# A change to a kernel

A Trainium2 kernel in Tile for eight cores. Each change is traced through the code before it is run; then its result is given, and at the end why.

## The inputs

From the reference program:

~~~python
kernel_name = 'mk_macaron_d1_jaxref_r8_7181f5'
~~~

The reference program's inputs, by name, type and shape, before any split over the cores:

~~~text
L0_attn_x: bfloat16 [8, 512, 128]
L0_attn_W_q: bfloat16 [128, 128]
L0_attn_W_k: bfloat16 [128, 128]
L0_attn_W_v: bfloat16 [128, 128]
L0_attn_W_o: bfloat16 [128, 128]
L0_ffn_ln1_g: bfloat16 [128]
L0_ffn_ln1_b: bfloat16 [128]
L0_ffn_Wqkv: bfloat16 [128, 384]
L0_ffn_bqkv: bfloat16 [384]
L0_ffn_Wo: bfloat16 [128, 128]
L0_ffn_bo: bfloat16 [128]
L0_ffn_ln2_g: bfloat16 [128]
L0_ffn_ln2_b: bfloat16 [128]
L0_ffn_gate_w: bfloat16 [128, 8]
L0_ffn_W1: bfloat16 [8, 128, 512]
L0_ffn_b1: bfloat16 [8, 512]
L0_ffn_W2: bfloat16 [8, 512, 128]
L0_ffn_b2: bfloat16 [8, 128]
L0_ffn_rW1: bfloat16 [128, 512]
L0_ffn_rb1: bfloat16 [512]
L0_ffn_rW2: bfloat16 [512, 128]
L0_ffn_rb2: bfloat16 [128]
L0_ffn_coef_w: bfloat16 [128, 2]
L0_ffn_coef_b: bfloat16 [2]
~~~

## The kernel

This version passes the check below.

~~~python
import math
import numpy as np
import concourse.bass as bass
from concourse import mybir
BF = mybir.dt.bfloat16
F32 = mybir.dt.float32
F16 = mybir.dt.float16
F32R = mybir.dt.float32r
AF = mybir.ActivationFunctionType
ALU = mybir.AluOpType
AX = mybir.AxisListType
PSUM = bass.MemoryType.PSUM
ACT = mybir.EngineType.Activation
PE = mybir.EngineType.PE
NT, H, E, EPS = 4, 16, 8, 1e-5
SCALE = 1.0 / math.sqrt(8.0)
ORDER = (8, 0, 1, 2, 3, 4, 5, 6, 7)
def input_shard_spec():
    return {"L0_attn_x": (("core_a", "core_b", "hbm"), None, None)}
def _rope_tables():
    pos = np.arange(512, dtype=np.float32)[:, None]
    fr = np.exp(-math.log(10000.0) * np.arange(0, 8, 2, dtype=np.float32) / 8).astype(np.float32)
    ang = (pos * fr).astype(np.float32)
    c, s = np.cos(ang).astype(np.float32), np.sin(ang).astype(np.float32)
    C = np.repeat(c, 2, axis=1)
    S = np.stack([-s, s], -1).reshape(512, 8)
    f = lambda a: a.reshape(128, NT, 8)
    return np.stack([f(C), f(S)], 1)
def kernel(tc, ins, outs):
    nc = tc.nc
    P = "L0_ffn_"
    V, G, A, T = nc.vector, nc.gpsimd, nc.scalar, nc.tensor
    out = outs[0]
    eye = np.eye(128, dtype=np.float32)
    rope_d = nc.inline_tensor(_rope_tables(), name="rope_tab")
    tab_d = nc.inline_tensor(np.ascontiguousarray(np.stack([eye, eye - np.float32(1 / 128)], 1)), name="eye_tab")
    def row(ap):
        return ap.rearrange("(a d) -> a d", a=1)
    def col(ap):
        return ap.rearrange("(d a) -> d a", a=1)
    with tc.tile_pool(name="cst", bufs=1) as cst, tc.tile_pool(name="wk", bufs=2) as wk, \
            tc.tile_pool(name="big", bufs=1) as big, tc.tile_pool(name="pp", bufs=8) as pp, tc.tile_pool(name="pr", bufs=8) as pr, \
            tc.tile_pool(name="ring", bufs=3, space=PSUM) as ring, tc.tile_pool(name="op", bufs=1, space=PSUM) as op, \
            tc.tile_pool(name="sd", bufs=1, space=PSUM) as sd:
        def ps(dt=F32, shape=None):
            return ring.tile(shape or [128, 2, 512], dt, name="ring")
        def ot():
            return op.tile([128, 512], F32, name="o")
        def side(dt=F32):
            return sd.tile([128, 512 if dt == F32 else 1024], dt, name="side")[:]
        xb = [cst.tile([128, 2, 128], BF, name="xb%d" % h) for h in range(2)]
        xr = ins["L0_attn_x"][0].rearrange("(p t) d -> p t d", p=128)
        for h in range(2):
            nc.sync.dma_start(xb[h][:], xr[:, 2 * h:2 * h + 2, :])
        tab = cst.tile([128, 2, 128], F32, name="tab")
        nc.scalar.dma_start(tab[:], tab_d[:])
        idf, imj = tab[:, 0, :], tab[:, 1, :]
        gbb = cst.tile([128, 4], BF, name="gbb")
        nc.scalar.dma_start(gbb[:, 0:1], col(ins[P + "ln1_g"][:]))
        nc.scalar.dma_start(gbb[:, 2:3], col(ins[P + "ln1_b"][:]))
        wqkv = cst.tile([128, 384], BF, name="wqkv")
        nc.sync.dma_start(wqkv[:], ins[P + "Wqkv"][:, :])
        bqkv = cst.tile([1, 384], BF, name="bqkv")
        nc.scalar.dma_start(bqkv[:], row(ins[P + "bqkv"][:]))
        nc.sync.dma_start(gbb[:, 1:2], col(ins[P + "ln2_g"][:]))
        nc.sync.dma_start(gbb[:, 3:4], col(ins[P + "ln2_b"][:]))
        b1r = cst.tile([128, 9, 512], BF, name="b1r")
        w1 = cst.tile([128, 9, 512], BF, name="w1")
        w2 = cst.tile([128, 9, 4, 128], BF, name="w2")
        nc.sync.dma_start(w1[:, 8, :], ins[P + "rW1"][:, :])
        for e0 in range(0, 8, 4):
            nc.sync.dma_start(w1[:, e0:e0 + 4, :], ins[P + "W1"][e0:e0 + 4].rearrange("e d f -> d e f"))
        nc.sync.dma_start(b1r[:, 8, :], row(ins[P + "rb1"][:]).to_broadcast([128, 512]))
        nc.sync.dma_start(b1r[:, 0:8, :], ins[P + "b1"][:, :].rearrange("(a e) f -> a e f", a=1).to_broadcast([128, 8, 512]))
        wo = cst.tile([128, 128], BF, name="wo")
        nc.sync.dma_start(wo[:], ins[P + "Wo"][:, :])
        bo = cst.tile([128, 128], BF, name="bo")
        G.memset(bo[:], 0.0)
        nc.sync.dma_start(bo[0:1, :], row(ins[P + "bo"][:]))
        gcw = cst.tile([128, 10], BF, name="gcw")
        nc.sync.dma_start(gcw[:, 0:8], ins[P + "gate_w"][:, :])
        nc.sync.dma_start(gcw[:, 8:10], ins[P + "coef_w"][:, :])
        gcb = cst.tile([1, 10], BF, name="gcb")
        V.memset(gcb[:], 0.0)
        nc.sync.dma_start(gcb[:, 8:10], row(ins[P + "coef_b"][:]))
        nc.sync.dma_start(w2[:, 8], ins[P + "rW2"][:, :].rearrange("(t f) d -> f t d", f=128))
        for e0 in range(0, 8, 4):
            nc.sync.dma_start(w2[:, e0:e0 + 4].rearrange("f e t d -> f (e t) d"),
                              ins[P + "W2"][e0:e0 + 4].rearrange("e (t f) d -> f (e t) d", f=128))
        b2 = cst.tile([128, 128], BF, name="b2")
        rb2 = cst.tile([128, 128], BF, name="rb2")
        G.memset(b2[:], 0.0)
        G.memset(rb2[:], 0.0)
        nc.sync.dma_start(b2[0:8, :], ins[P + "b2"][:, :])
        nc.sync.dma_start(rb2[0:1, :], row(ins[P + "rb2"][:]))
        rope = cst.tile([128, 2, NT, 8], F32, name="rope")
        nc.sync.dma_start(rope[:], rope_d[:])
        wat = cst.tile([128, 4, 128], BF, name="wat")
        for i, n in enumerate(("W_q", "W_k", "W_v", "W_o")):
            nc.sync.dma_start(wat[:, i, :], ins["L0_attn_" + n][:, :])
        mhalf = cst.tile([128, 4], F32, name="mhalf")
        V.memset(mhalf[:], -0.5)
        ohs = [cst.tile([128, 2, 128], F16, name="ohs%d" % h) for h in range(2)]
        for h in range(2):
            G.memset(ohs[h][:], 0.0)
        ones = cst.tile([128, 128], F16, name="ones")
        V.memset(ones[:], 1.0)
        onei = cst.tile([1, 128], F16, name="onei")
        V.memset(onei[:], 1.0 / 128)
        N = [[cst.tile([128, 2, H, 32], F16, name="N%d%d" % (h, t)) for t in range(2)] for h in range(2)]
        VA = [cst.tile([128, 2, H, 16], F16, name="VA%d" % h) for h in range(2)]
        VF = [cst.tile([128, 2, H, 32], F32R, name="VF%d" % h) for h in range(2)]
        for h, W in ((0, V), (1, G)):
            for t in range(2):
                W.memset(N[h][t][:, :, :, 24:32], 0.0)
                W.memset(N[h][t][:, 1, :, 24:25], 1.0)
            W.memset(VF[h][:].bitcast(F32), 0.0)
            W.memset(VF[h][:, :, 0:H:2, 8:9].bitcast(F32), 1.0)
            W.memset(VF[h][:, :, 1:H:2, 24:25].bitcast(F32), 1.0)
        onec = cst.tile([128, 1], F32, name="onec")
        V.memset(onec[:], 1.0)
        flag = cst.tile([128, 6, 32], F32, name="flag")
        def flat(a):
            return a.rearrange("p t d -> p (t d)")
        def ln_a(x, m, a, nm="bnmv"):
            mv = wk.tile([128, 2, 2], F32, name=nm)
            for t in range(2):
                st = wk.tile([128, 6], F32, name="bnst")
                V.bn_stats(st[:], x[:, t, :])
                V.bn_aggr(mv[:, t, :], st[:])
            return mv, rsq(mv, m, a, "a")
        def rsq(mv, m, a, nm):
            v = wk.tile([128, 2], F32, name="rsv" + nm)
            r = wk.tile([128, 2], F32, name="rsr" + nm)
            V.tensor_scalar(v[:], mv[:, :, 1], m, a, ALU.mult, ALU.add)
            G.tensor_tensor(r[:], v[:], mhalf[:, 0:2], op=ALU.pow)
            return r
        def x_hat(x, mv, xh):
            r = rsq(mv, 1.0, EPS, "b")
            for t in range(2):
                G.tensor_scalar(xh[:, t, :], x[:, t, :], mv[:, t, 0:1], r[:, t:t + 1], ALU.subtract, ALU.mult)
        def ln_b(x, mr):
            mv, r = mr
            y = wk.tile([128, 2, 128], F32, name="nrm")
            for t in range(2):
                V.tensor_scalar(y[:, t, :], x[:, t, :], mv[:, t, 0:1], r[:, t:t + 1], ALU.subtract, ALU.mult)
            return y
        def run(g):
            for _ in g:
                pass
        class Side:
            def __init__(self, *gens, skip=0):
                self.gens, self.skip = list(gens), skip
            def step(self):
                if self.skip:
                    self.skip -= 1
                    return None
                while self.gens:
                    try:
                        return next(self.gens[0])
                    except StopIteration:
                        self.gens.pop(0)
                return None
            def flush(self):
                while self.gens:
                    run(self.gens.pop(0))
        def hilo(y, off, tag, al=None):
            p = (al or side)()[:, 0:256]
            for t in range(2):
                last = T.transpose(p[:, 128 * t:128 * t + 128], y[:, t, :], idf)
            hi = wk.tile([128, 256], F16, name="hi" + tag)
            lo = wk.tile([128, 256], F16, name="lo" + tag)
            V.tensor_scalar(hi[:], p[:, 0:256], off, None, ALU.add)
            V.scalar_tensor_tensor(lo[:], p[:, 0:256], off, hi[:], ALU.add, ALU.subtract)
            return hi, lo, last.ins
        pool_last = []
        def build(p, h, t, ff, act, safe):
            nb = N[h][t]
            q3 = p[:, 0:256].rearrange("p (h d) -> p h d", d=8)
            v3 = p[:, 256:384].rearrange("p (h d) -> p h d", d=8)
            if not ff:
                m1 = wk.tile([128, 32, 8], F32, name="rm1")
                m2 = wk.tile([128, 32, 8], F32, name="rm2")
                tt = 2 * h + t
                V.tensor_tensor(m1[:], q3, rope[:, 0, tt:tt + 1, :].to_broadcast([128, 32, 8]), op=ALU.mult)
                s4 = q3.rearrange("p h (i two) -> p h i two", two=2)
                m4 = m2[:].rearrange("p h (i two) -> p h i two", two=2)
                r4 = rope[:, 1, tt:tt + 1, :].rearrange("p a (i two) -> p a i two", two=2)
                for z in range(2):
                    V.tensor_tensor(m4[:, :, :, z], s4[:, :, :, 1 - z], r4[:, :, :, z].to_broadcast([128, 32, 4]), op=ALU.mult)
                V.tensor_tensor(m1[:], m1[:], m2[:], op=ALU.add)
                q3 = m1[:]
            nall = nb[:].rearrange("p s h c -> p (s h) c")
            if not (act and t == 1 and ff):
                V.tensor_copy(nall[:, :, 0:8], q3)
            G.tensor_copy(nb[:, 0, :, 8:16], nb[:, 0, :, 0:8])
            pool_last.append(G.tensor_copy(nb[:, 1, :, 16:24], nb[:, 1, :, 0:8]).ins)
            if not safe:
                sq = wk.tile([128, H, 8], F32, name="sq")
                cc = wk.tile([128, H], F32, name="cc")
                V.scalar_tensor_tensor(sq[:], nb[:, 0, :, 0:8], -0.5 if ff else -0.35, nb[:, 0, :, 0:8], ALU.mult, ALU.mult)
            V.tensor_tensor(nb[:, 0, :, 16:24], q3[:, 0:16, :], nb[:, 0, :, 0:8], op=ALU.subtract)
            if not safe:
                V.tensor_reduce(cc[:], sq[:], axis=AX.X, op=ALU.add)
            V.tensor_tensor(nb[:, 1, :, 8:16], q3[:, 16:32, :], nb[:, 1, :, 0:8], op=ALU.subtract)
            if safe:
                V.memset(nb[:, 0, :, 24:25], 0.0)
            else:
                V.tensor_copy(nb[:, 0, :, 24], cc[:])
            cp = (lambda o, i: A.activation(o, i, AF.Copy)) if act else V.tensor_copy
            if ff and not safe:
                cp(VF[h][:, t, 0:H:2, 0:8], v3[:, 0:H:2, :])
                cp(VF[h][:, t, 1:H:2, 16:24], v3[:, 1:H:2, :])
            else:
                cp(VA[h][:, t, :, 0:8], v3)
        def prep(x, h, kind, xh, wts, act, r1, out, mid=None, safe=False, pm=None):
            ff = kind == "f"
            ring1 = lambda: ps()[:, 0, :]
            ring16 = lambda: ps(F16, [128, 2, 1024])[:, 0, :]
            side16 = lambda: side(F16)
            if pm is None:
                pm = (side, (side, ring1 if r1 and ff else side), (side16, ring16 if r1 else side16))
            both = pm[1][0] is not pm[1][1]
            mr = ln_a(x, 1.0 + EPS if ff else 1.0, EPS * EPS if ff else EPS, "bnmvp")
            if mid:
                yield
            y = ln_b(x, mr)
            yield
            yield
            hi, lo, last = hilo(y, 1.0 if ff else 0.0, "a", pm[0])
            yield None if ff else last
            QT = wk.tile([128, 8, 256], F16, name="QT%d" % h)
            out.append(QT)
            whi, wlo = wts
            pq = []
            for t in range(2):
                sl = slice(128 * t, 128 * t + 128)
                p = pm[1][t]()
                T.matmul(p[:, 0:384], hi[:, sl], whi, start=True, stop=False)
                last = T.matmul(p[:, 0:384], lo[:, sl], whi, start=False, stop=wlo is None)
                if wlo is not None:
                    last = T.matmul(p[:, 0:384], hi[:, sl], wlo, start=False, stop=True)
                pq.append(p)
                if t == 0 and not both:
                    build(p, h, t, ff, act, safe)
                yield last.ins if t else None
            if both:
                if act and ff:
                    A.activation(N[h][1][:].rearrange("p s h c -> p (s h) c")[:, :, 0:8], pq[1][:, 0:256].rearrange("p (h d) -> p h d", d=8), AF.Copy)
                for t in range(2):
                    build(pq[t], h, t, ff, act, safe)
            else:
                build(pq[1], h, 1, ff, act, safe)
            yield
            for t in range(2):
                sl = slice(128 * t, 128 * t + 128)
                nf = N[h][t][:].rearrange("p s h c -> p (s h c)")
                pt = pm[2][t]()
                for b in range(8):
                    last = T.transpose(pt[:, 128 * b:128 * b + 128], nf[:, 128 * b:128 * b + 128], idh[:])
                pv = pt[:].rearrange("p (b q) -> p b q", b=8)
                if act and t == 0:
                    A.activation(QT[:, :, sl], pv, AF.Copy)
                else:
                    V.tensor_copy(QT[:, :, sl], pv)
                if t and xh is not None:
                    x_hat(x, mr[0], xh)
                yield last.ins if t else None
        def s_batch(QTs, u):
            qh, g, kp = u
            s = [ps(), ps()]
            for z in range(2):
                for j in range(4):
                    js = slice(32 * j, 32 * j + 32)
                    last = T.matmul(s[j // 2][:, j % 2, 256 * z:256 * z + 256], QTs[kp][js, 4 + g, 128 * z:128 * z + 128],
                             QTs[qh][js, g, :], start=True, stop=True, skip_group_check=True)
            return s + [last.ins]
        def attend(QTs, us, side_, exp_pv, hook):
            nxt = s_batch(QTs, us[0])
            lag = []
            held = 4 if hook else 0
            def late_pv(ins):
                if ins is not None and lag:
                    with tc.issue_after(ins):
                        lag[0](0)
                        lag.pop(0)(1)
            for n, u in enumerate(us):
                s = nxt
                exps, pv = exp_pv(u)
                exps(s)
                if n + 1 < len(us) and n + 1 != held:
                    nxt = s_batch(QTs, us[n + 1])
                if n < held:
                    late_pv(side_.step())
                    late_pv(side_.step())
                else:
                    if lag:
                        lag[0](0)
                    side_.step()
                    if lag:
                        lag.pop(0)(1)
                    side_.step()
                lag.append(pv)
                if n + 1 == held:
                    while side_.gens:
                        late_pv(side_.step())
                    nxt = s_batch(QTs, us[4])
                    while lag:
                        late_pv(nxt[2])
                    side_ = hook
            lag[0](0)
            side_.step()
            lag[0](1)
            side_.flush()
        def attn_a(QTs, qh, side_, hook=None):
            Ob = ot()
            O = [Ob[:, 0:256], Ob[:, 256:512]]
            Ov = [o.rearrange("p (h c) -> p h c", c=16) for o in O]
            us = [(qh, g, kp) for kp in range(2) for g in range(4)]
            def exp_pv(u):
                _, g, kp = u
                pes = []
                def exps(s):
                    for c in range(2):
                        pe = pp.tile([128, 2, 512], F16, name="p16")
                        A.activation(pe[:], s[c][:], AF.Exp, scale=SCALE)
                        pes.append(pe)
                def pv(c):
                    for hz in range(2):
                        hd = 4 * g + 2 * c + hz
                        for z in range(2):
                            for t in range(2):
                                T.matmul(Ov[t][:, hd, 0:9], pes[c][:, hz, 256 * z + 128 * t:256 * z + 128 * t + 128],
                                         VA[kp][:, z, hd, 0:9], start=kp == 0 and hd == 0 and z == 0 and t == 0,
                                         stop=kp == 1 and z == 1, skip_group_check=True)
                return exps, pv
            attend(QTs, us, side_, exp_pv, hook)
            return O
        def attn_safe(QTs, qh):
            Ob = ot()
            O = [Ob[:, 0:256], Ob[:, 256:512]]
            for t in range(2):
                Ov = O[t].rearrange("p (h c) -> p h c", c=16)
                for h in range(H):
                    js, g = slice(32 * (h % 4), 32 * (h % 4) + 32), h // 4
                    s = ps()[:, 0, :]
                    for kp in range(2):
                        T.matmul(s[:, 256 * kp:256 * kp + 256], QTs[qh][js, g, 128 * t:128 * t + 128], QTs[kp][js, 4 + g, :],
                                 start=kp == 0, stop=True, skip_group_check=True)
                    mx = wk.tile([128, 1], F32, name="smx")
                    V.tensor_reduce(mx[:], s, axis=AX.X, op=ALU.max)
                    V.tensor_scalar(mx[:], mx[:], -SCALE, None, ALU.mult)
                    e = wk.tile([128, 512], F16, name="spe")
                    A.activation(e[:], s, AF.Exp, scale=SCALE, bias=mx[:])
                    pt = side(F16)
                    for kt in range(4):
                        T.transpose(pt[:, 128 * kt:128 * kt + 128], e[:, 128 * kt:128 * kt + 128], idh[:])
                    et = wk.tile([128, 512], F16, name="spt")
                    V.tensor_copy(et[:], pt[:, 0:512])
                    for kt in range(4):
                        T.matmul(Ov[:, h, 0:9], et[:, 128 * kt:128 * kt + 128], VA[kt // 2][:, kt % 2, h, 0:9],
                                 start=t == 0 and h == 0 and kt == 0, stop=kt == 3, skip_group_check=True)
            return O
        Os = [[big.tile([32, 2, 256], F32, name="Os%d%d" % (h, g)) for g in range(4)] for h in range(2)]
        def evac_act(o, i):
            A.activation(o, i, AF.Copy)
        def attn_f(QTs, qh, side_, hook=None):
            us = [(qh, g, kp) for kp in range(2) for g in range(4)] if qh == 0 else [(qh, g, kp) for g in range(4) for kp in range(2)]
            st = {}
            def exp_pv(u):
                _, g, kp = u
                pes = []
                def exps(s):
                    for c in range(2):
                        pe = pr.tile([128, 2, 512], F32R, name="pe")
                        A.activation(pe[:], s[c][:], AF.Exp, scale=SCALE)
                        pes.append(pe)
                def pv(c):
                    if c == 0 and (qh == 0 or kp == 0):
                        st["O"] = ot()
                    O = st["O"]
                    for z in range(2):
                        for hz in range(2):
                            T.matmul(O[0:32, 256 * c:256 * c + 256], VF[kp][:, z, 4 * g + 2 * c + hz, :], pes[c][:, hz, 256 * z:256 * z + 256],
                                     start=(qh == 0 or kp == 0) and c == 0 and z == 0 and hz == 0,
                                     stop=z == 1 and hz == 1 and (qh == 0 or kp == 1), skip_group_check=True)
                    if c == 1 and (qh == 0 or kp == 1):
                        dst = flat(Os[qh][g][:])
                        if qh == 0 and kp == 1:
                            V.tensor_tensor(dst, O[0:32, :], dst, op=ALU.add)
                        else:
                            (evac_act if hook else V.tensor_copy)(dst, O[0:32, :])
                return exps, pv
            attend(QTs, us, side_, exp_pv, hook)
        def epi_f(qh, *a):
            ob = side()
            O = [ob[:, 0:256], ob[:, 256:512]]
            for pr_ in range(8):
                for t in range(2):
                    T.transpose(O[t].rearrange("p (h c) -> p h c", c=16)[:, 2 * pr_:2 * pr_ + 2, :],
                                Os[qh][pr_ // 2][:, pr_ % 2, 128 * t:128 * t + 128], idf[0:32, 0:32])
            yield from epilogue(O, *a)
        def epilogue(O, wout, bout, resid, dst, fi):
            rc = wk.tile([128, 2, H], F32, name="rc")
            ctx = wk.tile([128, 2, 128], F16, name="ctx")
            for t in range(2):
                Ov = O[t].rearrange("p (h c) -> p h c", c=16)
                V.reciprocal(rc[:, t, :], Ov[:, :, 8])
                V.tensor_tensor(ctx[:, t, :].rearrange("p (h d) -> p h d", d=8), Ov[:, :, 0:8],
                                rc[:, t, :].rearrange("p (h a) -> p h a", a=1).to_broadcast([128, H, 8]), op=ALU.mult)
            lim = 1e30 if bout is not None else 1024.0
            fl = wk.tile([128, 32], F32, name="fl")
            rcf = rc[:].rearrange("p t h -> p (t h)")
            G.tensor_scalar(fl[:], rcf, 1e-30, None, ALU.is_ge)
            G.tensor_scalar(flag[:, fi, :], rcf, lim, None, ALU.is_le)
            G.tensor_tensor(flag[:, fi, :], flag[:, fi, :], fl[:], op=ALU.mult)
            yield
            pc = side(F16)
            ctxT = wk.tile([128, 256], F16, name="ctxT")
            for t in range(2):
                T.transpose(pc[:, 128 * t:128 * t + 128], ctx[:, t, :], idh[:])
            V.tensor_copy(ctxT[:], pc[:, 0:256])
            yield
            pw = side()
            for t in range(2):
                last = T.matmul(pw[:, 128 * t:128 * t + 128], ctxT[:, 128 * t:128 * t + 128], wout, start=True, stop=bout is None)
                if bout is not None:
                    T.matmul(pw[:, 128 * t:128 * t + 128], ones[:], bout, start=False, stop=True)
            V.tensor_tensor(flat(dst), pw[:, 0:256], flat(resid), op=ALU.add)
            yield last.ins
        def moe_pre(x1, o):
            y = ln_b(x1, ln_a(x1, 1.0, EPS))
            yield
            yield
            hi, lo, _ = hilo(y, 1.0, "m")
            o["hi"] = hi
            yield
            pl = side()
            lg = pl[:, 0:20].rearrange("p (t e) -> p t e", t=2)
            for t in range(2):
                sl = slice(128 * t, 128 * t + 128)
                T.matmul(lg[:, t, :], lo[:, sl], gw[:, 0, :], start=t == 0, stop=False, skip_group_check=True)
                T.matmul(lg[:, t, :], hi[:, sl], gw[:, 0, :], start=False, stop=False, skip_group_check=True)
                T.matmul(lg[:, t, :], hi[:, sl], gw[:, 1, :], start=False, stop=True, skip_group_check=True)
            mx = wk.tile([128, 2, 2], F32, name="mx")
            V.tensor_reduce(mx[:, :, 0], lg[:, :, 0:8], axis=AX.X, op=ALU.max)
            V.tensor_reduce(mx[:, :, 1], lg[:, :, 8:10], axis=AX.X, op=ALU.max)
            d = wk.tile([128, 2, 10], F32, name="gd")
            V.tensor_tensor(d[:, :, 0:8], lg[:, :, 0:8], mx[:, :, 0:1].to_broadcast([128, 2, 8]), op=ALU.subtract)
            oh = ohs[o["h"]]
            V.tensor_scalar(oh[:, :, 0:8], d[:, :, 0:8], 0.0, None, ALU.is_equal)
            V.tensor_tensor(d[:, :, 8:10], lg[:, :, 8:10], mx[:, :, 1:2].to_broadcast([128, 2, 2]), op=ALU.subtract)
            o["d"] = d
            yield
            pm = side(F16)
            for t in range(2):
                T.transpose(pm[:, 128 * t:128 * t + 128], oh[:, t, :], idh[:])
            ohT = wk.tile([128, 256], F16, name="ohT")
            V.tensor_copy(ohT[:], pm[:, 0:256])
            o["ohT"] = ohT
            yield
            xm = o["xm"] = []
            for k in range(4):
                pb = side()
                for z in range(2):
                    T.matmul(pb[:, 256 * z:256 * z + 256], sel[:, 2 * k + z, :], ohT[:], start=z == 0, stop=True, skip_group_check=True)
                x = wk.tile([128, 2, 256], F16, name="xm%d" % k)
                V.tensor_tensor(x[:], pb.rearrange("p (z q) -> p z q", z=2), hi[:].rearrange("p (a q) -> p a q", a=1).to_broadcast([128, 2, 256]), op=ALU.mult)
                xm += [x[:, 0, :], x[:, 1, :]]
                yield
        def moe_gate(d):
            th = wk.tile([128, 2, 10], F32, name="gth")
            A.activation(th[:], d[:], AF.Tanh, scale=0.5)
            den = wk.tile([128, 2, 10], F32, name="gden")
            V.tensor_scalar(den[:], th[:], -1.0, 1.0, ALU.mult, ALU.add)
            V.reciprocal(den[:], den[:])
            ee = wk.tile([128, 2, 10], F32, name="gee")
            V.scalar_tensor_tensor(ee[:], th[:], 1.0, den[:], ALU.add, ALU.mult)
            sm = wk.tile([128, 2, 2], F32, name="gsm")
            V.tensor_reduce(sm[:, :, 0], ee[:, :, 0:8], axis=AX.X, op=ALU.add)
            V.tensor_reduce(sm[:, :, 1], ee[:, :, 8:10], axis=AX.X, op=ALU.add)
            V.reciprocal(sm[:], sm[:])
            cf = wk.tile([128, 2, 2], F32, name="gcf")
            V.scalar_tensor_tensor(cf[:], ee[:, :, 8:10], 0.5, sm[:, :, 1:2].to_broadcast([128, 2, 2]), ALU.mult, ALU.mult)
            V.tensor_tensor(cf[:, :, 0], cf[:, :, 0], sm[:, :, 0], op=ALU.mult)
            return cf
        def moe_main(mp, x1, xin, dst, side_, late=None):
            hi = mp["hi"]
            base = wk.tile([128, 2, 128], F32, name="base")
            V.scalar_tensor_tensor(flat(base[:]), flat(x1), 0.5, flat(xin), ALU.mult, ALU.add)
            cf = mp["cf"]
            def w1s(e):
                p = ps()
                pv = p[:].rearrange("p a (b n) -> p (a b) n", b=2)
                mv = hi[:] if e == 8 else mp["xm"][e]
                for ft in range(4):
                    T.matmul(pv[:, ft, :], w1f[:, e, 128 * ft:128 * ft + 128], mv, start=ft % 2 == 0, stop=True, skip_group_check=True)
                return pv
            def w2s(i, e, hh, yp):
                for t in range(2):
                    sl = slice(128 * t, 128 * t + 128)
                    if i < 2:
                        T.matmul(yp[:, sl], ones[:] if e == 8 else mp["ohT"][:, sl], rb2[:] if e == 8 else b2[:], start=t == 0, stop=False, skip_group_check=True)
                    for ft in range(4):
                        T.matmul(yp[:, sl], hh[:, ft, sl], w2[:, e, ft, :], start=False, stop=ft == 3, skip_group_check=True)
                if e == 8:
                    for t in range(2):
                        V.scalar_tensor_tensor(base[:, t, :], yp[:, 128 * t:128 * t + 128], cf[:, t, 1:2], base[:, t, :], ALU.mult, ALU.add)
            pend = [w1s(ORDER[0]), w1s(ORDER[1])]
            lag = None
            for i, e in enumerate(ORDER):
                hh = pp.tile([128, 4, 256], F16, name="p16")
                A.activation(hh[:], pend.pop(0), AF.Gelu)
                if late and i == 7:
                    late()
                if i + 2 < 9:
                    pend.append(w1s(ORDER[i + 2]))
                side_.step()
                if lag:
                    w2s(*lag)
                side_.step()
                if i < 2:
                    ye = ot()
                lag = (i, e, hh, ye)
            w2s(*lag)
            side_.flush()
            for t in range(2):
                V.scalar_tensor_tensor(dst[:, t, :], ye[:, 128 * t:128 * t + 128], cf[:, t, 0:1], base[:, t, :], ALU.mult, ALU.add)
        def mst(i):
            M = cst.tile([128, 128], F32, name="M%d" % i)
            V.tensor_scalar(M[:], imj, gbf[:, i:i + 1], gbf[:, 2 + i:3 + i], ALU.mult, ALU.add)
            Mh = cst.tile([128, 2, 128], F16, name="Mh%d" % i)
            V.tensor_copy(Mh[:, 0, :], M[:])
            V.tensor_tensor(Mh[:, 1, :], M[:], Mh[:, 0, :], op=ALU.subtract)
            return Mh
        def fold(p, Mh, w, b, n):
            T.matmul(p, Mh[:, 0, :], w, start=True, stop=False)
            if n == 2:
                T.matmul(p, Mh[:, 1, :], w, start=False, stop=False)
            T.matmul(p, onei[:], b, start=False, stop=True)
        idh = cst.tile([128, 128], F16, name="idh")
        gbf = cst.tile([128, 4], F32, name="gbf")
        wq = cst.tile([128, 2, 384], F16, name="wq")
        w1f = cst.tile([128, 9, 512], F16, name="w1f")
        gw = cst.tile([128, 2, 10], F16, name="gw")
        idb = cst.tile([128, 128], BF, name="idb")
        watT = cst.tile([128, 512], BF, name="watT")
        sel = cst.tile([128, 8, 128], F16, name="sel")
        WF = (wq[:, 0, :], wq[:, 1, :])
        WA = (watT[:, 0:384], None)
        pair = lambda n: [big.tile([128, 2, 128], F32, name="%s%d" % (n, h)) for h in range(2)]
        mine = cst.tile([128, NT, 128], BF, name="mine")
        x1, xh, x2, x3 = pair("x1"), pair("xh"), pair("x2"), pair("x3")
        def setup_rest():
            for e in ORDER:
                q = side()
                T.matmul(q, Mh2[:, 0, :], w1[:, e, :], start=True, stop=True)
                V.scalar_tensor_tensor(w1f[:, e, :], b1r[:, e, :], 1.0 / 128, q, ALU.mult, ALU.add)
                yield
            with tc.issue_after(pool_last[3]):
                G.tensor_copy(idb[:], idf)
                G.tensor_copy(sel[:], idf[:, 0:8].rearrange("p (e a) -> p e a", a=1).to_broadcast([128, 8, 128]))
                for h in range(2):
                    G.memset(VA[h][:, :, :, 8:16], 1.0)
            pg = side()
            fold(pg[:, 0:10], Mh2, gcw[:], gcb[:], 2)
            V.tensor_copy(gw[:, 0, :], pg[:, 0:10])
            V.tensor_tensor(gw[:, 1, :], pg[:, 0:10], gw[:, 0, :], op=ALU.subtract)
            yield
            pw = side(F16).bitcast(BF)
            for i in range(4):
                T.transpose(pw[:, 128 * i:128 * i + 128], wat[:, i, :], idb[:])
            V.tensor_copy(watT[:], pw[:, 0:512])
            yield
        with tc.manual_schedule(engines={ACT, PE, mybir.EngineType.DVE}):
            QT = []
            rq = []
            def q1(h):
                if not rq:
                    rq.append(ps())
                return rq[0][:, h, :]
            o32 = lambda: ot()[:]
            o16 = lambda: op.tile([128, 1024], F16, name="o")[:]
            ring16 = lambda: ps(F16, [128, 2, 1024])[:, 0, :]
            side16 = lambda: side(F16)
            g0 = prep(xb[0][:], 0, "f", xh[0][:], WF, True, True, QT, mid=True, pm=(side, (side, lambda: q1(0)), (side16, ring16)))
            g1 = prep(xb[1][:], 1, "f", xh[1][:], WF, False, True, QT, mid=True, pm=(o32, (o32, lambda: q1(1)), (side16, o16)))
            next(g0)
            V.tensor_copy(gbf[:, 0:1], gbb[:, 0:1])
            V.tensor_scalar(gbf[:, 2:3], gbb[:, 2:3], 1.0 / 128, None, ALU.mult)
            Mh1 = mst(0)
            V.tensor_copy(idh[:], idf)
            next(g1)
            pq = ps()[:, 0, :]
            fold(pq[:, 0:384], Mh1, wqkv[:], bqkv[:], 2)
            A.activation(wq[:, 0, :], pq[:, 0:384], AF.Copy)
            next(g0)
            next(g1)
            V.tensor_tensor(wq[:, 1, :], pq[:, 0:384], wq[:, 0, :], op=ALU.subtract)
            next(g0)
            next(g0)
            next(g1)
            next(g1)
            next(g0)
            next(g0)
            next(g1)
            next(g1)
            next(g0)
            next(g0)
            next(g0)
            run(g0)
            V.tensor_copy(gbf[:, 1:2], gbb[:, 1:2])
            V.tensor_scalar(gbf[:, 3:4], gbb[:, 3:4], 1.0 / 128, None, ALU.mult)
            Mh2 = mst(1)
        with tc.manual_schedule(engines={ACT}):
            none = Side()
            for L in range(2):
                xin = (xb, x3)[L]
                dst = ([x2[0][:], x2[1][:]], [mine[:, 0:2, :], mine[:, 2:4, :]])[L]
                if L == 0:
                    sd0 = Side(g1, setup_rest())
                    sd1 = None
                else:
                    sd0 = Side(epilogue(O1, watT[:, 384:512], None, x2[1][:], x3[1][:], 3),
                               prep(x3[1][:], 1, "f", xh[1][:], WF, False, True, QT))
                    sd1 = Side()
                attn_f(QT, 0, sd0, sd1)
                mp0, mp1 = {"h": 0}, {"h": 1}
                attn_f(QT, 1, Side(epi_f(0, wo[:], bo[:], xh[0][:], x1[0][:], 4 * L), moe_pre(x1[0][:], mp0)))
                mp0["cf"] = moe_gate(mp0["d"])
                def late():
                    mp1["cf"] = moe_gate(mp1["d"])
                moe_main(mp0, x1[0][:], xin[0][:], dst[0],
                         Side(epi_f(1, wo[:], bo[:], xh[1][:], x1[1][:], 4 * L + 1), moe_pre(x1[1][:], mp1)), late)
                if L == 0:
                    QA = []
                    moe_main(mp1, x1[1][:], xin[1][:], dst[1], Side(prep(x2[0][:], 0, "a", None, WA, False, False, QA), skip=4))
                    O0 = attn_a(QA, 0, Side(prep(x2[1][:], 1, "a", None, WA, False, True, QA), skip=3), none)
                    QT = []
                    O1 = attn_a(QA, 1, Side(epilogue(O0, watT[:, 384:512], None, x2[0][:], x3[0][:], 2),
                                            prep(x3[0][:], 0, "f", xh[0][:], WF, False, False, QT)))
                else:
                    cnt = wk.tile([1, 1], mybir.dt.int32, name="cnt")
                    def count():
                        fm = wk.tile([128, 1], F32, name="fm")
                        V.tensor_reduce(fm[:], flag[:].rearrange("p a b -> p (a b)"), axis=AX.X, op=ALU.min)
                        fp = side()
                        T.matmul(fp[0:1, 0:1], fm[:], onec[:], start=True, stop=True)
                        V.tensor_copy(cnt[:], fp[0:1, 0:1])
                        yield
                    res = wk.tile([128, 2, 128], BF, name="res")
                    moe_main(mp1, x1[1][:], xin[1][:], res[:], Side(count(), skip=8))
                    rv = nc.values_load(cnt[0:1, 0:1], min_val=0, max_val=128)
        with tc.If(rv >= 128) as arm:
            V.tensor_copy(mine[:, 2:4, :], res[:])
        with arm.Else():
            xs = xb
            for L in range(3):
                ff = L != 1
                QT = []
                for h in range(2):
                    run(prep(xs[h][:], h, "f" if ff else "a", xh[h][:] if ff else None, WF if ff else WA, False, False, QT, safe=True))
                for h in range(2):
                    O = attn_safe(QT, h)
                    if ff:
                        run(epilogue(O, wo[:], bo[:], xh[h][:], x1[h][:], h))
                    else:
                        run(epilogue(O, watT[:, 384:512], None, xs[h][:], x3[h][:], h))
                if ff:
                    for h in range(2):
                        mp = {"h": h}
                        run(moe_pre(x1[h][:], mp))
                        mp["cf"] = moe_gate(mp["d"])
                        moe_main(mp, x1[h][:], xs[h][:], x2[h][:] if L == 0 else mine[:, 2 * h:2 * h + 2, :], Side())
                xs = (x2, x3, None)[L]
        every = cst.tile([128, 8, 512], BF, name="every")
        with tc.collective(replica_groups=[list(range(8))], shared_outs=[every[:]], sems=1) as cc:
            (recv,) = cc.sems
            cc.remote_dma_broadcast_einops(every[:], mine[:].rearrange("p t d -> p (t d)"), remote_sem=recv, repeat="R p f -> S p R f")
            cc.wait_inc(recv, 16, acquire=[every[:]])
        ov = out.rearrange("r (p t) d -> p r (t d)", p=128)
        for q, eng in enumerate((nc.sync, nc.scalar)):
            eng.dma_start(ov[:, 4 * q:4 * q + 4, :], every[:, 4 * q:4 * q + 4, :])
~~~

## The check

Each version is built for the chip and then run in the instruction-level simulator with its race detector on. The run must end, and the outputs must be finite and agree with the reference within bounds. A version can fail by a data race, a semaphore race, a deadlock, NaN or inf, wrong values, a read of memory that it has not written, or a refusal by the build. The simulator fills memory that was never written with NaN and refuses most reads of bytes that still belong to an earlier tile. Tile gives a tile its slot at its first write; tiles of one tag take their slots in the order in which the code first writes them, while other ready work may be reordered; a deadlock over slots is found when the kernel is built.

## Change 1, to the kernel above

~~~diff
--- before.py
+++ after.py
@@ -53,11 +53,11 @@
         for h in range(2):
             nc.sync.dma_start(xb[h][:], xr[:, 2 * h:2 * h + 2, :])
         tab = cst.tile([128, 2, 128], F32, name="tab")
-        nc.scalar.dma_start(tab[:], tab_d[:])
         idf, imj = tab[:, 0, :], tab[:, 1, :]
         gbb = cst.tile([128, 4], BF, name="gbb")
         nc.scalar.dma_start(gbb[:, 0:1], col(ins[P + "ln1_g"][:]))
-        nc.scalar.dma_start(gbb[:, 2:3], col(ins[P + "ln1_b"][:]))
+        nc.gpsimd.dma_start(gbb[:, 2:3], col(ins[P + "ln1_b"][:]))
+        nc.scalar.dma_start(tab[:], tab_d[:])
         wqkv = cst.tile([128, 384], BF, name="wqkv")
         nc.sync.dma_start(wqkv[:], ins[P + "Wqkv"][:, :])
         bqkv = cst.tile([1, 384], BF, name="bqkv")
@@ -484,12 +484,12 @@
             V.scalar_tensor_tensor(cf[:], ee[:, :, 8:10], 0.5, sm[:, :, 1:2].to_broadcast([128, 2, 2]), ALU.mult, ALU.mult)
             V.tensor_tensor(cf[:, :, 0], cf[:, :, 0], sm[:, :, 0], op=ALU.mult)
             return cf
-        def moe_main(mp, x1, xin, dst, side_, late=None):
+        def moe_main(mp, x1, xin, dst, side_, late=None, after=None):
             hi = mp["hi"]
             base = wk.tile([128, 2, 128], F32, name="base")
             V.scalar_tensor_tensor(flat(base[:]), flat(x1), 0.5, flat(xin), ALU.mult, ALU.add)
             cf = mp["cf"]
-            def w1s(e):
+            def w1s(e, mp=mp):
                 p = ps()
                 pv = p[:].rearrange("p a (b n) -> p (a b) n", b=2)
                 mv = hi[:] if e == 8 else mp["xm"][e]
@@ -506,7 +506,7 @@
                 if e == 8:
                     for t in range(2):
                         V.scalar_tensor_tensor(base[:, t, :], yp[:, 128 * t:128 * t + 128], cf[:, t, 1:2], base[:, t, :], ALU.mult, ALU.add)
-            pend = [w1s(ORDER[0]), w1s(ORDER[1])]
+            pend = [mp.get("w1") or w1s(ORDER[0]), w1s(ORDER[1])]
             lag = None
             for i, e in enumerate(ORDER):
                 hh = pp.tile([128, 4, 256], F16, name="p16")
@@ -515,6 +515,8 @@
                     late()
                 if i + 2 < 9:
                     pend.append(w1s(ORDER[i + 2]))
+                elif after and i == 7:
+                    after["w1"] = w1s(ORDER[0], after)
                 side_.step()
                 if lag:
                     w2s(*lag)
@@ -574,41 +576,25 @@
             yield
         with tc.manual_schedule(engines={ACT, PE, mybir.EngineType.DVE}):
             QT = []
-            rq = []
-            def q1(h):
-                if not rq:
-                    rq.append(ps())
-                return rq[0][:, h, :]
-            o32 = lambda: ot()[:]
-            o16 = lambda: op.tile([128, 1024], F16, name="o")[:]
-            ring16 = lambda: ps(F16, [128, 2, 1024])[:, 0, :]
-            side16 = lambda: side(F16)
-            g0 = prep(xb[0][:], 0, "f", xh[0][:], WF, True, True, QT, mid=True, pm=(side, (side, lambda: q1(0)), (side16, ring16)))
-            g1 = prep(xb[1][:], 1, "f", xh[1][:], WF, False, True, QT, mid=True, pm=(o32, (o32, lambda: q1(1)), (side16, o16)))
+            g0 = prep(xb[0][:], 0, "f", xh[0][:], WF, True, True, QT, mid=True)
+            g1 = prep(xb[1][:], 1, "f", xh[1][:], WF, False, False, QT, mid=True)
             next(g0)
+            next(g1)
             V.tensor_copy(gbf[:, 0:1], gbb[:, 0:1])
             V.tensor_scalar(gbf[:, 2:3], gbb[:, 2:3], 1.0 / 128, None, ALU.mult)
             Mh1 = mst(0)
             V.tensor_copy(idh[:], idf)
-            next(g1)
             pq = ps()[:, 0, :]
             fold(pq[:, 0:384], Mh1, wqkv[:], bqkv[:], 2)
             A.activation(wq[:, 0, :], pq[:, 0:384], AF.Copy)
             next(g0)
-            next(g1)
-            V.tensor_tensor(wq[:, 1, :], pq[:, 0:384], wq[:, 0, :], op=ALU.subtract)
             next(g0)
             next(g0)
+            V.tensor_tensor(wq[:, 1, :], pq[:, 0:384], wq[:, 0, :], op=ALU.subtract)
+            for _ in range(5):
+                next(g0)
+            run(g0)
             next(g1)
-            next(g1)
-            next(g0)
-            next(g0)
-            next(g1)
-            next(g1)
-            next(g0)
-            next(g0)
-            next(g0)
-            run(g0)
             V.tensor_copy(gbf[:, 1:2], gbb[:, 1:2])
             V.tensor_scalar(gbf[:, 3:4], gbb[:, 3:4], 1.0 / 128, None, ALU.mult)
             Mh2 = mst(1)
@@ -631,7 +617,7 @@
                 def late():
                     mp1["cf"] = moe_gate(mp1["d"])
                 moe_main(mp0, x1[0][:], xin[0][:], dst[0],
-                         Side(epi_f(1, wo[:], bo[:], xh[1][:], x1[1][:], 4 * L + 1), moe_pre(x1[1][:], mp1)), late)
+                         Side(epi_f(1, wo[:], bo[:], xh[1][:], x1[1][:], 4 * L + 1), moe_pre(x1[1][:], mp1)), late, mp1)
                 if L == 0:
                     QA = []
                     moe_main(mp1, x1[1][:], xin[1][:], dst[1], Side(prep(x2[0][:], 0, "a", None, WA, False, False, QA), skip=4))
~~~

### Trace

1. The hunks, in order.
   - Load hunk: the `tab` load moves behind the `gbb[:, 0:1]` load on the scalar queue, and the `gbb[:, 2:3]` load moves to gpsimd.
   - `moe_main` hunks: a new argument `after`, `w1s(e, mp=mp)`, a first entry `mp.get("w1") or w1s(ORDER[0])`, and at `i == 7` the line `after["w1"] = w1s(ORDER[0], after)`. These touch PSUM tag `ring` (3 slots of two banks) and the dictionary `mp1`.
   - Prologue hunk: `q1`, `o32`, `o16` and the explicit `pm` tuples go. `g1` gets `r1=False`. The write of `wq[:, 1, :]` moves. `g1` is advanced fewer times. This touches tags `side`, `ring`, `o`, `QT1`.
   - Call hunk: `mp1` is passed as `after` by the `moe_main(mp0, ...)` call in both layers.

2. Loads. `nc.gpsimd.dma_start(gbb[:, 2:3], ...)` copies a DRAM vector into an SBUF column; the column view adds no transpose flag, and the destination `gbb` is BF as it was on the scalar queue. Is a reader left without an order? The reader is `V.tensor_scalar(gbf[:, 2:3], gbb[:, 2:3], ...)`, traced after the load, so Tile draws the wait. `tab` is written before `idf` is first read in `hilo` and before `mst(0)` reads `imj`. Both loads hold.

3. Prologue, `g0`. The yields of `prep` with `mid=True` are: Y1 after `ln_a`; Y2 after `ln_b`; Y3 at once; Y4 after `hilo`; Y5 and Y6 after the two projection blocks; Y7 after the builds; Y8 and Y9 after the two transpose blocks. `g0` takes one `next`, then three more, reaching Y4. Only then is `wq[:, 1, :]` written, and the following five reach Y9. The first read of `wlo` is on the way to Y5, so it follows its write. `idh` is written before Y8. The question of an unwritten `wq` is answered by that count.

4. PSUM in the prologue. With `pm is None`, `g0` takes `side` in `hilo`, `side` for t=0, `ring1` for t=1, then `side16` and `ring16`. One `side` slot serves these in turn: the t=0 tile is last read in `build(pq[0], ...)`, traced before the first transposes write `side16`. `ring` holds `pq`, one `ring1` and one `ring16`, three at most. No cycle in the engine order is visible there.

5. Prologue, `g1`. It now gets two `next` calls, one after the first `next(g0)` and one after `run(g0)`. That reaches Y2. In the passing code it got six and stood at Y6, with three left to reach Y9. Now seven remain: #3 (nothing), #4 `hilo`, #5 and #6 projections, #7 the second build, #8 the write of `QT[:, :, 0:128]`, #9 the write of `QT[:, :, 128:256]`. The list entry `QT[1]` is appended during #5.

6. Do seven steps fit before the first read of `QT[1]`? For L=0, `sd0 = Side(g1, setup_rest())`, `sd1 = None`, and `attn_f(QT, 0, sd0, sd1)` calls `attend` with `hook` None. So `held = 4 if hook else 0` gives 0, and the test `n + 1 != held` is always true. Each trip issues `nxt = s_batch(QTs, us[n + 1])` first and only then steps the side twice:
   - n=0: `s_batch(us[1])`, then #3 and #4.
   - n=1: `s_batch(us[2])`, then #5 and #6.
   - n=2: `s_batch(us[3])`, then #7 and #8.
   - n=3: `s_batch(us[4])`, and only afterwards #9.
   
   For `qh == 0` the list runs `for kp in range(2) for g in range(4)`, so `us[4]` is (0, 0, 1).

7. What `us[4]` reads. `QTs[kp][js, 4 + g, 128 * z:128 * z + 128]` with kp=1 and z in (0, 1) takes columns 0:128 and 128:256 of block 4 of `QT1`. Columns 0:128 were written in #8. Columns 128:256 are written by `V.tensor_copy(QT[:, :, sl], pv)` at t=1, which is #9, traced after these matmuls.

8. Could a reorder save it? Tile derives dependencies from the traced order. The read comes first, so the later copy is a write after a read and must wait for the matmul; no edge runs the other way. ACT alone is manually ordered in this section, but freedom on PE does not let a write overtake an earlier traced read. Could older data lie there? This is the first tile of tag `QT1`, whose slot is obtained at #8; nothing in the kernel wrote its second half. The stationary operand with z=1 therefore comes from bytes never written, on every schedule. In the passing code #7 to #9 end in trip n=1, which closes the place that is open here.

9. The safe arm does not undo this. NaN scores would spoil the compared reciprocals and may select `Else`, but the read itself has already happened.

10. The prefetched `w1`. At `i == 7`, `w1s(ORDER[0], after)` has e=8, since `ORDER[0]` is 8. The operand is `mv = hi[:] if e == 8 else mp["xm"][e]`. The new parameter `mp` changes only the second branch; `hi` is the closure's `hi = mp["hi"]` from the enclosing call, namely that of `mp0`. So `mp1["w1"]` holds the router-free expert's hidden values for half 0's tokens, and `moe_main(mp1, ...)` consumes them for half 1 through `pend = [mp.get("w1") or ...]`. That is a second, independent fault: finite wrong values in half 1.

11. Ring room for that prefetch: at i=7 `pend` keeps only the tile for i=8, and the extra tile makes two live among three slots. Its first reader is the next call's first Gelu. Space is not the problem.

12. Ranking. The read of the unwritten half of `QT1` occurs in the first attention of layer 0 and is certain; the wrong `hi` acts later, between the two halves' expert stages. The first failure is forecast as a read of memory never written, with NaN as its visible form, and the wrong values behind it.

Verdict before the run: it reads memory that it has not written, or goes out of bounds (chance of passing: 3 in 100).

### Result

The version read memory that it had not written, or went out of bounds.

~~~text
concourse.bass_interp.WorkerFailure: Worker process crashed during simulation: 1 (exit code 1), 2 (exit code 1), 3 (exit code 1), 4 (exit code 1), 5 (exit code 1), 6 (exit code 1), 7 (exit code 1), 8 (exit code 1)
Worker 1 raised RuntimeError: Attempt to read data for sbuf tensor QT1_398 (id: 94) accessed memory that's uninitialized
(The other workers' errors are in this exception's `raised`, and on stderr.)
~~~

## Trying a fix

Steps 5 to 7 hold: `QT1_398`, reported by worker 1, is `QT1`, whose columns 128:256 `s_batch` for `us[4]` reads before `g1` writes them. `g1` needs one more advance beforehand. Step 10's wrong `hi` is cured by selecting it from the passed `mp`.

~~~diff
--- before.py
+++ after.py
@@ -493,5 +493,5 @@
                 p = ps()
                 pv = p[:].rearrange("p a (b n) -> p (a b) n", b=2)
-                mv = hi[:] if e == 8 else mp["xm"][e]
+                mv = mp["hi"][:] if e == 8 else mp["xm"][e]
                 for ft in range(4):
                     T.matmul(pv[:, ft, :], w1f[:, e, 128 * ft:128 * ft + 128], mv, start=ft % 2 == 0, stop=True, skip_group_check=True)
@@ -595,4 +595,5 @@
                 next(g0)
             run(g0)
+            next(g1)
             next(g1)
             V.tensor_copy(gbf[:, 1:2], gbb[:, 1:2])
~~~

The added advance emits nothing and leaves six steps, #4 to #9, which trips n=0 to n=2 hold exactly; both halves of `QT1` precede `us[4]`. The prefetch then reads `mp1["hi"]`, set by the sixth of the fourteen side steps before i=7. At most three `ring` tiles are live there. The remaining risk is a scheduling conflict from the new prologue or the truth test on the stored view. Chance of passing: 86 in 100.

The patched version passed the check.

The run confirms that the two edits together pass the check; neither was run alone, so the `hi` edit is not proven by itself, and the patched version was not run on a chip. The patch cures both faults: one brings the last write of `QT1` before its reader in the traced order, the other selects the right operand. It gives up no part of the change, and the prefetch stays. The printed lines show no further place to mend.

## Why change 1 failed

The deciding rule, from the code: the write must be traced before the read. Traced later, the copy only has to wait for the matmul. The first kernel was protected by six `next(g1)` calls, which ended the generator's work on `QT1` in trip n=1.

The prefetch has its own rule: a nested function that is given another half's dictionary must take every operand that belongs to a half from it, not one from the enclosing call; `w1f` serves both halves and needs no such care.

A chip's scores would be unreliable too (inferred, not run): the matmul would take whatever bytes the slot held.

The trace in hindsight. The verdict before the first run was right, though the visible form was a RuntimeError at the read, not NaN. Steps 5 to 7 decided it, and their yields and trips agree with the code.

Two further details are off. Step 2 places the first read of `idf` in `hilo`, but `V.tensor_copy(idh[:], idf)` is traced before it; the load is traced before both, so the conclusion of step 2 stands. Step 11 counts two live tiles, but the tile that the Gelu of i=7 reads can still be live, which makes three; they still fit. Step 9's "may select `Else`" is a guess that nothing rests on and no run shows.

The result settles that a read of unwritten memory in `QT1` is met first; that it is the second half follows from the code.

Step 10's second fault is real in the printed lines, but its effect was not run. The patched version does not have it, because the operand there is `mp["hi"][:]`.

To carry over. When a change alters how far a generator is advanced before a loop that steps it, recount the remaining yields per trip and check that each part of a shared tile is written, in the traced order, before the instruction that first reads that part.
